# A change to a kernel

A Trainium2 kernel in raw Bass. Each change is traced through the code before it is run; then its result is given, and at the end why.

## The inputs

The reference program's inputs, by name, type and shape:

~~~text
x: float32 [32, 64, 256]
ctx_2048: float32 [32, 64, 256]
g_xattn: float32 [1]
g_ffn: float32 [1]
L0_xattn_gamma: float32 []
L0_ffn_router_weight: float32 [16, 256]
L0_ffn_router_bias: float32 [16]
L0_ffn_gate_up_proj: float32 [16, 256, 512]
L0_ffn_gate_up_proj_bias: float32 [16, 512]
L0_ffn_down_proj: float32 [16, 256, 256]
L0_ffn_down_proj_bias: float32 [16, 256]
~~~

## The kernel

This version passes the check below. Parts that the changes do not touch are left out, as marked.

~~~python
from contextlib import ExitStack
import concourse.bass as bass
from concourse import mybir
F32 = mybir.dt.float32
BF16 = mybir.dt.bfloat16
U32 = mybir.dt.uint32
I32 = mybir.dt.int32
ALU = mybir.AluOpType
ACT = mybir.ActivationFunctionType
AX = mybir.AxisListType
IndexOnAxis = bass.IndirectOffsetOnAxis
P = 128
EPS = 1e-5
ALPHA = 1.702
LIMIT = 7.0
HEADS = 8
TOPK = 4
MROW = 96
MB_PARTS = 3
def flamingo_gated_kernel(nc, x, ctx_in, g_xattn, g_ffn, gamma, router_w, router_b,
                          gate_up, gate_up_b, down, down_b, out):
    NB, CH, L = x.shape
    DH = CH // HEADS
    E, H, F2 = gate_up.shape
    D = F2 // 2
    TOK = NB * CH
    NT = TOK // P
    PAIRS = 2 * HEADS
    HC = H // P
    SCALE = float(DH) ** -0.5
    NPROD = 6
    STK = NPROD * DH
    REGION = P + TOK
    ROWS = E * REGION + P
    YSLOTS = 12
    PW = H + E
    MT = (TOK * TOPK - E) // P + E
    MWORDS = (MT + 5) // 4
    SKIP = 2 * TOK * TOPK
# ... lines 40 to 43 left out
    stacks = nc.dram_tensor("stacks", [NT, 2 * NPROD, P, L], BF16, kind="Internal").ap()
    att_raw = nc.dram_tensor("att_raw", [NB * 2, P, L], F32, kind="Internal").ap()
    rden_dram = nc.dram_tensor("rden_dram", [NB * HEADS, L], F32, kind="Internal").ap()
    xd = nc.dram_tensor("xd", [ROWS, PW], F32, kind="Internal").ap()
    yd = nc.dram_tensor("yd", [TOPK * TOK, H], F32, kind="Internal").ap()
    with ExitStack() as stack:
        def sb(name, shape, dt):
            return stack.enter_context(nc.sbuf_tensor(name, shape, dt))
        def sem(name):
            return stack.enter_context(nc.semaphore(name))
        bank = [stack.enter_context(nc.psum_tensor(f"bank{i}", [P, 512], F32)) for i in range(8)]
        S1, ST = bank[0:2], bank[2:4]
        PV, MVB, HB, RB = bank[4:8]
        GU, XTB, ATB, YB = bank[0:2], bank[2], bank[3], bank[4:6]
        wgu = sb("wgu", [P, E, HC, F2], F32)
        wdn = sb("wdn", [P, E, HC, H], F32)
        xs = sb("xs", [P, NT, L], F32)
# ... lines 61 to 70 left out
        qf = work[:, 5632:5888]
# ... lines 72 to 76 left out
        ysb = work[:, o:o + 4 * H].rearrange("p (s f) -> p s f", s=4)
        o += 4 * H
        xT = work[:, o:o + 2 * H].rearrange("p (s f) -> p s f", s=2)
        o += 2 * H
        actT = work[:, o:o + 2 * D].rearrange("p (s f) -> p s f", s=2)
        o += 2 * D
        gub = work[:, o:o + 2 * F2].rearrange("p (s f two) -> p s f two", s=2, two=2)
        o += 2 * F2
        glu = work[:, o:o + 2 * D].rearrange("p (s f) -> p s f", s=2)
        o += 2 * D
        act = work[:, o:o + 2 * D].rearrange("p (s f) -> p s f", s=2)
        assert o + 2 * D <= 7680
        yk = area[:].rearrange("p (s k f) -> p s k f", s=YSLOTS, k=TOPK)
        st1 = sb("st1", [P, 6], F32)
        mv1 = sb("mv1", [P, 2, 2], F32)
        rs1 = sb("rs1", [P, 2, 2], F32)
        st2 = sb("st2", [P, 6], F32)
        mv2 = sb("mv2", [P, 2, 2], F32)
        rs2 = sb("rs2", [P, 2, 2], F32)
        mx = sb("mx", [P, 2, PAIRS], F32)
        mrem = sb("mrem", [P, 2, PAIRS], F32)
        mpart = sb("mpart", [P, 2, MB_PARTS, PAIRS], BF16)
        mT = sb("mT", [MB_PARTS * PAIRS, 2, P], BF16)
        nat = sb("nat", [P, 2, L], F32)
        den = sb("den", [P, 2, 32], F32)
        rden = sb("rden", [P, 2, 32], F32)
        rdb = sb("rdb", [P, L], F32)
        pay = sb("pay", [P, 2, PW], F32)
        hT = sb("hT", [P, HC, P], F32)
        zpay = sb("zpay", [P, PW], F32)
        wr = sb("wr", [P, HC, E], F32)
        wr_nat = sb("wr_nat", [E, H], F32)
        br = sb("br", [P, E], F32)
        lg = sb("lg", [P, E], F32)
# ... lines 111 to 124 left out
        minus_half = sb("minus_half", [P, 1], F32)
        ident = sb("ident", [P, P], F32)
        identb = sb("identb", [P, P], BF16)
        before = sb("before", [P, P], BF16)
# ... lines 129 to 137 left out
        cnt, tiles_of, ends, begins, base, started, done, held = (sb(n, [P, E], F32) for n in
            ("cnt", "tiles_of", "ends", "begins", "base", "started", "done", "held"))
        cnti = sb("cnti", [P, 2, E], I32)
        sums = work[:, 4096:4096 + E * E].rearrange("p (a e) -> p a e", a=E)
        ntab = sb("ntab", [P, 4], F32)
        etab = sb("etab", [1, 4 * MWORDS + 2], F32)
        word = sb("word", [1, MWORDS], F32)
        tab_row = sb("tab_row", [1, MT], I32)
        tab_word = sb("tab_word", [1, MWORDS], I32)
        idxc = sb("idxc", [P, 4], U32)
        names = """passed x_in small_in w_in bias_in consts gates_ready wr_T wr_ready
            stats1 var1 var2 rstd1 q_ready k1_ready q1_ready kr_ready rem_ready k2_ready q2_ready split_ready stats1_link
            scores scores_T max_ready exp_ready pv_ready mpart_ready mpart_link m_T m_T_copied
            v_T v_T_copied o_copied rden_ready x1_ready x1_link stats2 stats2_link rstd2 h_ready h_T
            h_T_copied logits route_link route1 ranks route2 scattered counts table_link tile_rows_ready tile_rows_T table_ready stacks_set half_set zpay_set late_link late_consts
            x_T x_T_copied gu_ready act_T act_T_copied y_ready y_copied biased gate_ready sig_ready act_link
            act_ready dest_ready wts_link wts_ready exp_w fin_ready rd_out zero_in x_in_next x_in_late setup_link sum_link pow_link""".split()
        S = {n: sem(n) for n in names}
        parts_out = [sem(f"parts_out{i}") for i in range(2)]
        stk_in = [sem(f"stk_in{i}") for i in range(4)]
        mrow_in = [sem(f"mrow_in{i}") for i in range(4)]
        cs_in = [sem(f"cs_in{i}") for i in range(2)]
        cv_in = [sem(f"cv_in{i}") for i in range(2)]
        o_out = sem("o_out")
        nat_in = [sem(f"nat_in{i}") for i in range(2)]
        rdb_in = sem("rdb_in")
        sc_out = [sem(f"sc_out{i}") for i in range(2)]
        xt_in = [sem(f"xt_in{i}") for i in range(4)]
        y_out = [sem(f"y_out{i}") for i in range(4)]
        yk_in = [sem(f"yk_in{i}") for i in range(YSLOTS)]
        fin_out = sem("fin_out")
        class Step:
            def __init__(self, half, odd):
                self.half, self.odd, self.loop = half, odd, not isinstance(half, int)
            def on(self, lag):
                return self.loop or 0 <= 2 * self.half + self.odd - lag < NT
            def tile(self, lag):
                a, odd = divmod(self.odd - lag, 2)
                return 2 * self.half + 2 * a + odd, self.half + a, odd
            def least(self, v, small):
                return self.loop or v >= small
        LAST = NT + 5
        def steps(eng, body):
            for t in range(-2, 6):
                body(Step(t // 2, t % 2))
            with eng.Fori(3, 7) as half:
                body(Step(half, 0))
                body(Step(half, 1))
            for t in range(14, LAST):
                body(Step(t // 2, t % 2))
        def wait(eng, step, s, v):
            if step.least(v, 1):
                eng.wait_ge(s, v)
        def settle(eng):
            eng.sem_inc(S["passed"], 1)
        def chain(eng, s, per, u):
            count = [0]
            def link(ins):
                count[0] += 1
                assert count[0] <= per
                ins.then_inc(s, 1)
                eng.wait_ge(s, u * per + count[0])
            return link
        def chunk_loop(eng, body):
            for i in range(-1, 4):
                body(i // 4, i % 4)
            last = (MT - 1) // 4
            with eng.Fori(1, last) as quarter:
                for r in range(4):
                    body(quarter, r)
            for i in range(4 * last, MT + 2):
                body(i // 4, i % 4)
        def etile(quarter, r, lag):
            a, slot = divmod(r - lag, 4)
            i = 4 * quarter + 4 * a + slot
            return i, quarter + a, slot, (not isinstance(i, int)) or 0 <= i < MT
        def tile_rows(rows, u):
            return rows[bass.ds(P * u, P)].rearrange("(a d) l -> d a l", d=DH)
        def experts_of(eng, quarter):
            held_word = eng.value_load(tab_word[0:1, bass.ds(quarter, 1)], min_val=0, max_val=2 ** 24 - 1)
            return lambda k: (held_word >> (4 * (k + 2))) & (E - 1)
        block = stack.enter_context(nc.Block())
        @block.sync
        def _(sp):
            sp.dma_start(xs[:, 0], tile_rows(x_rows, 0)).then_inc(S["x_in"], 16)
            sp.dma_start(cs[:, 0], tile_rows(ctx_rows, 0)).then_inc(cs_in[0], 16)
            sp.dma_start(xs[:, 1], tile_rows(x_rows, 1)).then_inc(S["x_in"], 16)
            for t in (2, 3):
                sp.dma_start(xs[:, t], tile_rows(x_rows, t)).then_inc(S["x_in_next"], 16)
            sp.dma_start(gates[:, 0:1], g_xattn.rearrange("(a b) -> a b", a=1).to_broadcast([P, 1])).then_inc(S["small_in"], 16)
            sp.dma_start(gates[:, 1:2], g_ffn.rearrange("(a b) -> a b", a=1).to_broadcast([P, 1])).then_inc(S["small_in"], 16)
# ... lines 229 to 231 left out
            def stack_read(s, u, uh, r, b):
                sp.wait_ge(parts_out[r], 48 * (uh + 1))
                settle(sp)
                wait(sp, s, S["scores_T"], PAIRS * (u - 2) + HEADS * (b + 1))
                settle(sp)
                src = stacks[bass.ds(u, 1)].rearrange("o (two i) (d a) l -> (o i d) two a l", two=2, a=PAIRS)
                slot = 2 * r + b
                sp.dma_start(stk[0:STK, slot], src[:, :, HEADS * b:HEADS * (b + 1)]).then_inc(stk_in[slot], 16)
            def bias_load(to, rows, four):
                some = slice(4 * four, 4 * four + 4)
                sp.dma_start(to[:, some], rows[some].unsqueeze(0).to_broadcast([P, 4, rows.shape[1]])).then_inc(S["bias_in"], 16)
            def slot_bias(slot):
                sp.wait_ge(S["scores_T"], HEADS * (2 * NT - 3 + slot))
                bias_load(bias_gu, gate_up_b, slot)
            def body(s):
                t = None if s.loop else 2 * s.half + s.odd
                if s.on(3):
                    u, uh, r = s.tile(3)
# ... lines 250 to 253 left out
                if s.on(0):
                    stack_read(s, *s.tile(0), 1)
                if t == 0:
                    for v in range(4, NT):
                        sp.dma_start(xs[:, v], tile_rows(x_rows, v)).then_inc(S["x_in_late"], 16)
                if s.on(-2) and (s.loop or t > -2):
                    u, uh, r = s.tile(-2)
# ... lines 261 to 265 left out
                if s.on(-1):
                    u, uh, r = s.tile(-1)
# ... lines 268 to 278 left out
                if s.on(3):
                    u, uh, r = s.tile(3)
# ... lines 281 to 286 left out
                if s.on(2):
                    u, uh, r = s.tile(2)
# ... lines 289 to 293 left out
                    sp.dma_start(den[:, r], src[DH].rearrange("a (s i) -> a s i", s=8)).then_inc(nat_in[r], 16)
                    wait(sp, s, S["x1_ready"], u - 1)
                    settle(sp)
                    sp.dma_start(nat[:, r], src[0:DH]).then_inc(nat_in[r], 16)
                if t == NT + 2:
                    slot_bias(3)
                if s.on(-1):
                    if t == -1:
                        sp.wait_ge(S["stacks_set"], 2)
                    stack_read(s, *s.tile(-1), 0)
                if t == NT:
                    bias_load(bias_dn, down_b, 0)
                if s.on(0):
                    expert = s.tile(0)[0]
# ... lines 308 to 313 left out
                if t in range(4):
                    sp.wait_ge(S["zpay_set"], 1)
                    to = xd[4 * t * REGION:4 * (t + 1) * REGION].rearrange("(e r) f -> r e f", e=4)
                    sp.dma_start(to[0:P], zpay[:].unsqueeze(1).to_broadcast([P, 4, PW])).then_inc(S["zero_in"], 16)
                if t == 4:
                    sp.dma_start(xd[E * REGION:ROWS], zpay[:]).then_inc(S["zero_in"], 16)
                if t == NT - 2:
                    bias_load(bias_dn, down_b, 1)
# ... lines 322 to 327 left out
            sp.wait_ge(S["tile_rows_ready"], 1)
            sp.wait_ge(S["zero_in"], 16 * (E // 4 + 1))
            for r in range(2):
                sp.wait_ge(sc_out[r], 16 * TOPK * NT // 2)
            def expert_loads(quarter, r):
                i, iq, slot, on = etile(quarter, r, -1)
                if on:
                    if not isinstance(iq, int) or iq >= 1:
                        sp.wait_ge(S["x_T"], i - 3)
                        sp.wait_ge(S["dest_ready"], i - 3)
                    row = sp.value_load(tab_row[0:1, bass.ds(i, 1)], min_val=0, max_val=ROWS - P)
                    sp.dma_start(xt[:, slot], xd[bass.ds(row, P)]).then_inc(xt_in[slot], 16)
# ... lines 340 to 345 left out
            for u in range(NT):
                sp.wait_ge(S["fin_ready"], u + 1)
                if u + YSLOTS < NT:
                    sp.dma_start(yk[:, u], yv[u + YSLOTS]).then_inc(yk_in[u], 16)
                sp.dma_start(tile_rows(out_rows, u), xs[:, u]).then_inc(fin_out, 16)
            sp.wait_ge(fin_out, 16 * NT)
        @block.gpsimd
        def _(pool):
            nc.gpsimd.memset(minus_half[:], -0.5).then_inc(S["half_set"], 1)
            pool.wait_ge(S["half_set"], 1)
            nc.gpsimd.memset(stk[:, :, 0].bitcast(F32), 0.0).then_inc(S["stacks_set"], 1)
            nc.gpsimd.memset(zpay[:, 0:H], 0.0)
            nc.gpsimd.memset(zpay[:, H:PW].bitcast(U32), SKIP).then_inc(S["zpay_set"], 1)
            def constants():
# ... lines 360 to 369 left out
                nc.gpsimd.iota(iota_i[:, 0], pattern=[[0, TOPK], [1, E]], base=0, channel_multiplier=0)
                nc.gpsimd.iota(iota_i[:, 1], pattern=[[TOK, TOPK], [0, E]], base=0, channel_multiplier=0)
                nc.gpsimd.iota(iota_i[:, 2], pattern=[[0, TOPK], [REGION, E]], base=P, channel_multiplier=0)
                link(nc.gpsimd.iota(tok_i[:], pattern=[[P, NT]], base=0, channel_multiplier=1))
                nc.gpsimd.tensor_copy(iota_f[:], iota_i[:])
                link(nc.gpsimd.tensor_copy(tok_f[:], tok_i[:]))
                nc.gpsimd.tensor_copy(tok_f[:], tok_f[:]).then_inc(S["consts"], 1)
                pool.wait_ge(S["consts"], 1)
                nc.gpsimd.memset(etab[:], 0.0)
                nc.gpsimd.memset(upto[:], 1.0)
                nc.gpsimd.tensor_scalar(minus_row[:], tok_f[:, 0:1], float(-P), float(-P), ALU.mult, ALU.add)
                nc.gpsimd.tensor_copy(tile_no[:], tok_f[:, 0:1]).then_inc(S["late_link"], 1)
                pool.wait_ge(S["late_link"], 1)
                nc.gpsimd.affine_select(out=upto[:], in_=upto[:], compare_op=ALU.is_ge, fill=0.0, base=0,
                                        pattern=[[1, E], [-1, E]], channel_multiplier=0).then_inc(S["late_consts"], 1)
            def rstd(rs, u, r, got, done):
                pool.wait_ge(got, u + 1)
                settle(pool)
                nc.gpsimd.tensor_tensor(rs[:, r, 1:2], rs[:, r, 0:1], minus_half[:], ALU.pow).then_inc(done, 1)
            def max_parts(s, b):
                n = 2 * s.tile(0)[0] + b
                b = b % 2
                pool.wait_ge(S["max_ready"], HEADS * (n + 1))
                link = chain(pool, S["mpart_link"], 3, n)
                wait(pool, s, S["m_T"], n - 1)
                settle(pool)
                link(nc.gpsimd.tensor_copy(mpart[:, b, 0], mx[:, b]))
                link(nc.gpsimd.tensor_tensor(mrem[:, b], mx[:, b], mpart[:, b, 0], ALU.subtract))
                settle(pool)
                link(nc.gpsimd.tensor_copy(mpart[:, b, 1], mrem[:, b]))
                nc.gpsimd.tensor_tensor(mpart[:, b, 2], mrem[:, b], mpart[:, b, 1], ALU.subtract).then_inc(S["mpart_ready"], 1)
            def scatter_rows(s, choices):
                u, uh, r = s.tile(5)
                pool.wait_ge(S["route2"], u + 1)
                settle(pool)
                for k in choices:
                    nc.gpsimd.indirect_dma_start(out=xd, out_offset=IndexOnAxis(slots[:, r, k:k + 1], 0),
                                                 in_=pay[:, r], in_offset=None).then_inc(sc_out[r], 16)
            def body(s):
                t = None if s.loop else 2 * s.half + s.odd
                tail = not s.loop and t > NT
                if t == -1:
                    constants()
                if s.on(1):
                    max_parts(s, -1)
                if s.on(4):
                    u, uh, r = s.tile(4)
                    rstd(rs2, u, r, S["var2"], S["rstd2"])
                if s.on(5):
                    scatter_rows(s, range(TOPK) if tail else (0,))
                if s.on(-2):
                    u, uh, r = s.tile(-2)
                    pool.wait_ge(S["k1_ready"], u + 1)
                    nc.gpsimd.tensor_tensor(kr[:], cs[:, r], parts[:, r, K1], ALU.subtract).then_inc(S["kr_ready"], 1)
                    rstd(rs1, u, r, S["var1"], S["rstd1"])
                if s.on(0):
                    max_parts(s, 0)
                if s.on(3):
                    u, uh, r = s.tile(3)
                    pool.wait_ge(nat_in[r], 32 * (uh + 1))
                    pool.wait_ge(rdb_in, 16 * (u + 1))
                    link = chain(pool, S["x1_link"], 1, u)
                    link(nc.gpsimd.tensor_tensor(nat[:, r], nat[:, r], rdb[:], ALU.mult))
                    nc.gpsimd.tensor_tensor(xs[:, u], xs[:, u], nat[:, r], ALU.add).then_inc(S["x1_ready"], 1)
                if s.on(-2):
                    u, uh, r = s.tile(-2)
                    pool.wait_ge(S["q1_ready"], u + 1)
                    nc.gpsimd.tensor_tensor(qf[:], qf[:], parts[:, r, Q1], ALU.subtract).then_inc(S["rem_ready"], 1)
                if s.on(5) and not tail:
                    scatter_rows(s, (1,))
                if s.on(-2):
                    u, uh, r = s.tile(-2)
                    pool.wait_ge(S["k2_ready"], u + 1)
                    nc.gpsimd.tensor_tensor(parts[:, r, K3], kr[:], parts[:, r, K2], ALU.subtract)
                    pool.wait_ge(S["q2_ready"], u + 1)
                    nc.gpsimd.tensor_tensor(parts[:, r, Q3], qf[:], parts[:, r, Q2], ALU.subtract).then_inc(S["split_ready"], 1)
                if s.on(5) and not tail:
                    scatter_rows(s, (2, 3))
            steps(pool, body)
            def scatter(quarter, r):
                i, iq, slot, on = etile(quarter, r, 2)
                if on:
                    pool.wait_ge(S["y_copied"], i + 1)
                    settle(pool)
                    nc.gpsimd.indirect_dma_start(out=yd, out_offset=IndexOnAxis(idxc[:, slot:slot + 1], 0),
                                                 in_=ysb[:, slot], in_offset=None, bounds_check=TOPK * TOK - 1,
                                                 oob_is_err=False).then_inc(y_out[slot], 16)
            chunk_loop(pool, scatter)
        @block.scalar
        def _(act_e):
            def body(s):
# ... lines 461 to 466 left out
                for b in range(2):
                    for j in range(HEADS):
                        if s.on(1):
                            u = s.tile(1)[0]
                            n = PAIRS * u + HEADS * b + j
                            act_e.wait_ge(S["scores_T"], n + 1)
                            wait(act_e, s, S["pv_ready"], 2 * (2 * u + b - 1) + j // 4 + 1)
                            nc.scalar.activation(prob[:, j], ST[j % 2][:], ACT.Exp, scale=SCALE).then_inc(S["exp_ready"], 1)
                        at = HEADS * b + j
                        if s.on(-2):
                            u, uh, r = s.tile(-2)
                            if at == 5:
                                act_e.wait_ge(cs_in[r], 16 * (uh + 1))
                                wait(act_e, s, parts_out[r], 48 * uh)
                                wait(act_e, s, S["split_ready"], u)
                                nc.scalar.copy(parts[:, r, K1], cs[:, r]).then_inc(S["k1_ready"], 1)
                            if at == 10:
                                act_e.wait_ge(S["q_ready"], u + 1)
                                nc.scalar.copy(parts[:, r, Q1], qf[:]).then_inc(S["q1_ready"], 1)
                            if at == 9:
                                act_e.wait_ge(S["kr_ready"], u + 1)
                                nc.scalar.copy(parts[:, r, K2], kr[:]).then_inc(S["k2_ready"], 1)
                            if at == 13:
                                act_e.wait_ge(S["rem_ready"], u + 1)
                                nc.scalar.copy(parts[:, r, Q2], qf[:]).then_inc(S["q2_ready"], 1)
                        if at == 8 and s.on(0):
                            t, th, r = s.tile(0)
                            act_e.wait_ge(S["v_T"], t + 1)
                            wait(act_e, s, S["pv_ready"], 4 * (t - 1))
                            nc.scalar.copy(vt[:, r, :, :, 0:DH],
                                           HB[:, 0:2 * P].rearrange("p (c j v) -> p c j v", c=2, j=PAIRS)).then_inc(S["v_T_copied"], 1)
                        if j == 3 and (s.on(0) if b else s.on(1)):
                            n = 2 * s.tile(0)[0] + b - 1
                            rm = (b - 1) % 2
                            slot = (2 * s.odd + b - 1) % 4
                            act_e.wait_ge(S["m_T"], n + 1)
                            wait(act_e, s, mrow_in[(slot - 2) % 4], 16 * ((s.half if 2 * s.odd + b - 1 >= 0 else s.half - 1) + (1 if slot >= 2 else 0)))
                            nc.scalar.copy(mT[:, rm], MVB[0:MB_PARTS * PAIRS, 0:P // 2].bitcast(BF16)).then_inc(S["m_T_copied"], 1)
                        if j == 3 and (s.on(1) if b else s.on(2)):
                            n = 2 * s.tile(0)[0] + b - 3
                            act_e.wait_ge(S["pv_ready"], 2 * (n + 1))
                            wait(act_e, s, o_out, 16 * n)
                            nc.scalar.copy(osb[:], PV[:]).then_inc(S["o_copied"], 1)
                        if j == 4:
                            if s.on(0) if b else s.on(1):
                                n = 2 * s.tile(0)[0] + b - 1
# ... lines 513 to 515 left out
                            if s.on(1) if b else s.on(2):
                                n = 2 * s.tile(0)[0] + b - 3
# ... lines 518 to 520 left out
                        if at == 7 and s.on(4):
                            u = s.tile(4)[0]
                            act_e.wait_ge(S["h_T"], u + 1)
                            wait(act_e, s, S["logits"], u)
                            nc.scalar.copy(hT[:], HB[:, 2 * P:4 * P].rearrange("p (c q) -> p c q", c=HC)).then_inc(S["h_T_copied"], 1)
            steps(act_e, body)
            act_e.wait_ge(S["wts_link"], 1)
            nc.scalar.activation(wts[:], wts[:], ACT.Exp).then_inc(S["exp_w"], 1)
            def expert_act(quarter, r):
                i, iq, slot, on = etile(quarter, r, -1)
# ... lines 531 to 536 left out
                if on:
                    act_e.wait_ge(S["gate_ready"], i + 1)
                    if not isinstance(i, int) or i >= 2:
                        act_e.wait_ge(S["act_ready"], i - 1)
                    nc.scalar.activation(glu[:, slot % 2], gub[:, slot % 2, :, 0], ACT.Sigmoid, scale=ALPHA).then_inc(S["sig_ready"], 1)
                i, iq, slot, on = etile(quarter, r, 1)
                if on:
# ... lines 544 to 549 left out
        def _(dve):
            nc.vector.memset(PV[:], 0.0)
            def route(s, at):
                u, uh, r = s.tile(4)
                if s.on(4):
                    done = 10 * u
                    if at == 10:
                        dve.wait_ge(S["logits"], u + 1)
                        nc.vector.tensor_tensor(lg[:], RB[:, 0:E], br[:], ALU.add).then_inc(S["route_link"], 1)
                    if at == 11:
                        dve.wait_ge(S["route_link"], done + 1)
                        settle(dve)
                        nc.vector.max(best[:], lg[:]).then_inc(S["route_link"], 1)
                    if at == 12:
                        dve.wait_ge(S["route_link"], done + 2)
                        nc.vector.tensor_copy(top[:, bass.ds(u, 1)], best[:].unsqueeze(1))
                        nc.vector.max_index(tidx[:], best[:], lg[:]).then_inc(S["route_link"], 1)
                        dve.wait_ge(S["route_link"], done + 3)
                        nc.vector.tensor_copy(tidf[:], tidx[:, 0:TOPK]).then_inc(S["route_link"], 1)
                    if at == 13:
                        dve.wait_ge(S["route_link"], done + 4)
                        nc.vector.tensor_tensor(hot[:], e_iota, tidf[:].unsqueeze(2).to_broadcast([P, TOPK, E]),
                                                ALU.is_equal).then_inc(S["route_link"], 1)
                    if at == 14:
                        dve.wait_ge(S["route_link"], done + 5)
                        with nc.allow_low_precision("counts up to 16"):
                            nc.vector.tensor_reduce(pick[:, r], hot[:].rearrange("p k e -> p e k"), AX.X, ALU.add).then_inc(S["route_link"], 1)
                        nc.vector.tensor_tensor(tmp[:], hot[:], k_base, ALU.mult).then_inc(S["route_link"], 1)
                    if at == 15:
                        dve.wait_ge(S["route_link"], done + 7)
                        nc.vector.tensor_tensor(seen[:, 1 - r], seen[:, r], pick[:, r], ALU.add).then_inc(S["route1"], 1)
                        nc.vector.tensor_reduce(dst[:], tmp[:].rearrange("p k e -> p e k"), AX.X, ALU.add).then_inc(S["route_link"], 1)
                u, uh, r = s.tile(5)
                if s.on(5):
                    done = 10 * u + 8
                    if at == 0:
                        dve.wait_ge(S["route_link"], done)
                        settle(dve)
                        nc.vector.tensor_scalar(pay[:, r, H:PW].bitcast(U32), dst[:], tok_f[:, bass.ds(u, 1)], None, ALU.add)
                    if at == 2:
                        dve.wait_ge(S["ranks"], u + 1)
                        nc.vector.tensor_tensor(slot_base[:], RB[:, E:2 * E], e_region, ALU.add).then_inc(S["route_link"], 1)
                    if at == 3:
                        dve.wait_ge(S["route_link"], done + 1)
                        nc.vector.tensor_tensor(tmp[:], hot[:], slot_base[:].unsqueeze(1).to_broadcast([P, TOPK, E]),
                                                ALU.mult).then_inc(S["route_link"], 1)
                    if at == 4:
                        dve.wait_ge(S["route_link"], done + 2)
                        with nc.allow_low_precision("whole numbers under 2 ** 24"):
                            nc.vector.tensor_reduce(slots[:, r], tmp[:], AX.X, ALU.add).then_inc(S["route2"], 1)
            def body(s):
                if not s.loop and 2 * s.half + s.odd == -1:
                    nc.vector.memset(stk[:, :, 1].bitcast(U32), 0xBF80BF80).then_inc(S["stacks_set"], 1)
                if not s.loop and 2 * s.half + s.odd == 1:
                    dve.wait_ge(S["consts"], 1)
                    dve.wait_ge(S["gates_ready"], 1)
                    nc.vector.tensor_tensor(gates[:, 2:3], gates[:, 0:1], gates[:, 2:3], ALU.mult).then_inc(S["gates_ready"], 1)
                    dve.wait_ge(S["gates_ready"], 2)
                for at in range(PAIRS):
                    b, j = divmod(at, HEADS)
                    if s.on(0):
                        t = s.tile(0)[0]
                        dve.wait_ge(S["scores"], PAIRS * t + at + 1)
                        if j == 0:
                            wait(dve, s, S["mpart_ready"], 2 * t + b - 1)
                        nc.vector.tensor_reduce(mx[:, b, 2 * j:2 * j + 2], S1[j % 2][:].rearrange("p (c l) -> p c l", c=2),
                                                AX.X, ALU.max).then_inc(S["max_ready"], 1)
                    if s.on(4) and at == 0:
                        u, uh, r = s.tile(4)
                        dve.wait_ge(S["x1_ready"], u + 1)
                        nc.vector.bn_stats(st2[:], xs[:, u]).then_inc(S["stats2_link"], 1)
                    if s.on(4) and at == 1:
                        u, uh, r = s.tile(4)
                        dve.wait_ge(S["stats2_link"], u + 1)
                        settle(dve)
                        nc.vector.bn_aggr(mv2[:, r], st2[:]).then_inc(S["stats2"], 1)
                    if s.on(-2) and at == 5:
                        u, uh, r = s.tile(-2)
                        if s.loop or u >= 4:
                            dve.wait_ge(S["x_in_late"], 16 * (NT - 4))
                        elif u >= 2:
                            dve.wait_ge(S["x_in_next"], 32)
                        else:
                            dve.wait_ge(S["x_in"], 32)
                        nc.vector.bn_stats(st1[:], xs[:, u]).then_inc(S["stats1_link"], 1)
                    if s.on(-2) and at == 6:
                        u, uh, r = s.tile(-2)
                        dve.wait_ge(S["stats1_link"], u + 1)
                        settle(dve)
                        nc.vector.bn_aggr(mv1[:, r], st1[:]).then_inc(S["stats1"], 1)
                    if s.on(4) and at == 2:
                        u, uh, r = s.tile(4)
                        dve.wait_ge(S["stats2"], u + 1)
                        nc.vector.tensor_scalar(rs2[:, r, 0:1], mv2[:, r, 1:2], EPS, None, ALU.add).then_inc(S["var2"], 1)
                    if s.on(-2) and at == 7:
                        u, uh, r = s.tile(-2)
                        dve.wait_ge(S["stats1"], u + 1)
                        nc.vector.tensor_scalar(rs1[:, r, 0:1], mv1[:, r, 1:2], EPS, None, ALU.add).then_inc(S["var1"], 1)
                    if s.on(4) and at == 4:
                        u, uh, r = s.tile(4)
                        dve.wait_ge(S["rstd2"], u + 1)
                        wait(dve, s, sc_out[r], 16 * TOPK * uh)
                        nc.vector.tensor_scalar(pay[:, r, 0:H], xs[:, u], mv2[:, r, 0:1], rs2[:, r, 1:2],
                                                ALU.subtract, ALU.mult).then_inc(S["h_ready"], 1)
                    if s.on(-2) and at == 9:
                        u, uh, r = s.tile(-2)
                        dve.wait_ge(S["rstd1"], u + 1)
                        wait(dve, s, S["split_ready"], u)
                        nc.vector.tensor_scalar(qf[:], xs[:, u], mv1[:, r, 0:1], rs1[:, r, 1:2],
                                                ALU.subtract, ALU.mult).then_inc(S["q_ready"], 1)
                    if s.on(2) and at == 13:
                        u, uh, r = s.tile(2)
                        dve.wait_ge(nat_in[r], 32 * (uh + 1))
                        wait(dve, s, S["rd_out"], 16 * (u - 1))
                        nc.vector.reciprocal(rden[:, r], den[:, r]).then_inc(S["pow_link"], 1)
                    if s.on(2) and at == 14:
                        u, uh, r = s.tile(2)
                        dve.wait_ge(S["pow_link"], u + 1)
                        nc.vector.tensor_scalar(rden[:, r], rden[:, r], gates[:, 2:3], None, ALU.mult).then_inc(S["rden_ready"], 1)
                    route(s, at)
            steps(dve, body)
            link = chain(dve, S["table_link"], 21, 0)
            dve.wait_ge(S["counts"], 1)
            dve.wait_ge(S["late_consts"], 1)
            link(nc.vector.tensor_copy(cnt[:], RB[:, 0:E]))
# ... lines 675 to 694 left out
            def tile_of_word(k):
                return etab[:, k:k + 4 * (MWORDS - 1) + 1:4]
            link(nc.vector.scalar_tensor_tensor(word[:], tile_of_word(5), 16.0, tile_of_word(4), ALU.mult, ALU.add))
            for k in (3, 2, 1):
                link(nc.vector.scalar_tensor_tensor(word[:], word[:], 16.0, tile_of_word(k), ALU.mult, ALU.add))
            nc.vector.scalar_tensor_tensor(tab_word[:], word[:], 16.0, tile_of_word(0), ALU.mult, ALU.add).then_inc(S["table_ready"], 1)
            wlink = chain(dve, S["wts_link"], 4, 0)
            wlink(nc.vector.tensor_tensor(wts[:], top[:, :, 0:TOPK], top[:, :, 0:1].to_broadcast([P, NT, TOPK]), ALU.subtract))
            dve.wait_ge(S["exp_w"], 1)
            wlink(nc.vector.tensor_reduce(wsum[:], wts[:], AX.X, ALU.add))
            wlink(nc.vector.reciprocal(wsum[:], wsum[:]))
            wlink(nc.vector.tensor_scalar(wsum[:], wsum[:], gates[:, 1:2], None, ALU.mult))
            nc.vector.tensor_tensor(wts[:], wts[:], wsum[:].unsqueeze(2).to_broadcast([P, NT, TOPK]), ALU.mult).then_inc(S["wts_ready"], 1)
            dve.wait_ge(S["table_ready"], 1)
            dve.wait_ge(S["bias_in"], 128)
            turn = {}
            def expert_dve(quarter, r):
# ... lines 712 to 715 left out
                if on:
                    e = turn["expert"](r)
                    dve.wait_ge(xt_in[slot], 16 * (iq + 1))
                    if not isinstance(i, int) or i >= 4:
                        dve.wait_ge(y_out[slot], 16 * iq)
                    nc.vector.tensor_copy(idxc[:, slot:slot + 1], xt[:, slot, bass.ds(e + H, 1)].bitcast(U32)).then_inc(S["dest_ready"], 1)
                    dve.wait_ge(S["gu_ready"], i + 1)
                    link = chain(dve, S["act_link"], 2, i)
# ... lines 724 to 734 left out
                if on:
                    dve.wait_ge(S["sig_ready"], i + 1)
                    link(nc.vector.tensor_tensor(glu[:, slot % 2], gate, glu[:, slot % 2], ALU.mult))
                    if not isinstance(i, int) or i >= 2:
                        dve.wait_ge(S["act_T"], i - 1)
                    nc.vector.scalar_tensor_tensor(act[:, slot % 2], up, 1.0, glu[:, slot % 2], ALU.add, ALU.mult).then_inc(S["act_ready"], 1)
            chunk_loop(dve, expert_dve)
            for u in range(0, NT, 2):
                for k in range(TOPK):
                    for v in (u, u + 1):
                        if k == 0:
                            dve.wait_ge(yk_in[v % YSLOTS], 16 * (v // YSLOTS + 1))
                        else:
                            dve.wait_ge(S["sum_link"], 3 * u + 2 * (k - 1) + (v - u) + 1)
                        ins = nc.vector.scalar_tensor_tensor(xs[:, v], yk[:, v % YSLOTS, k], wts[:, v, k:k + 1],
                                                             xs[:, v], ALU.mult, ALU.add)
                        ins.then_inc(S["sum_link"] if k < TOPK - 1 else S["fin_ready"], 1)
        @block.tensor
        def _(pe):
# ... lines 754 to 759 left out
            def value_product(s, n, lag, b, quad, c):
                u, uh, r = s.tile(lag)
                if c == 0:
                    pe.wait_ge(S["exp_ready"], HEADS * n + 4 * quad + 4)
                    if quad == 0:
                        wait(pe, s, S["o_copied"], n)
                        pe.wait_ge(S["v_T_copied"], u + 1)
                for jj in range(4):
# ... lines 768 to 773 left out
            def body(s):
                t = s.tile(0)[0]
                for at in range(PAIRS):
                    b, j = divmod(at, HEADS)
                    if s.on(1):
                        u, uh, r = s.tile(1)
                        slot = 2 * r + b
                        n = PAIRS * u + at
                        if j == 0:
                            pe.wait_ge(mrow_in[slot], 16 * (uh + 1))
                        wait(pe, s, S["exp_ready"], n - 1)
                        for c in range(2):
                            ins = nc.tensor.matmul(ST[j % 2][:, c * L:(c + 1) * L],
# ... lines 787 to 789 left out
                    if s.on(0):
                        t, th, r = s.tile(0)
                        slot = 2 * r + b
                        if j == 0:
                            pe.wait_ge(stk_in[slot], 16 * (th + 1))
                        wait(pe, s, S["max_ready"], PAIRS * t + at - 1)
                        for c in range(2):
                            ins = nc.tensor.matmul(S1[j % 2][:, c * L:(c + 1) * L],
# ... lines 798 to 800 left out
                    if at == 0 and s.on(5):
                        u, uh, r = s.tile(5)
                        pe.wait_ge(S["route1"], u + 1)
                        nc.tensor.matmul(RB[:, E:2 * E], before[:], pick[:, r], start=True, stop=False)
                        nc.tensor.matmul(RB[:, E:2 * E], ones[:], seen[:, r], start=False, stop=True).then_inc(S["ranks"], 1)
                    if at == 4 and s.on(0):
                        t, th, r = s.tile(0)
                        pe.wait_ge(cv_in[r], 16 * (th + 1))
                        wait(pe, s, S["v_T_copied"], t)
                        for c in range(2):
                            ins = nc.tensor.transpose(HB[:, c * P:(c + 1) * P], cv[:, r, c * P:(c + 1) * P], ident[:])
                        ins.then_inc(S["v_T"], 1)
                    if j == 3 and (s.on(0) if b else s.on(1)):
                        n = 2 * t + b - 1
                        pe.wait_ge(S["mpart_ready"], n + 1)
                        wait(pe, s, S["m_T_copied"], n)
                        settle(pe)
                        nc.tensor.transpose(MVB[0:MB_PARTS * PAIRS, 0:P // 2].bitcast(BF16),
                                            mpart[:, (b - 1) % 2].rearrange("p s j -> p (s j)"),
                                            identb[:]).then_inc(S["m_T"], 1)
                    if at == 6 and s.on(4):
                        u, uh, r = s.tile(4)
                        pe.wait_ge(S["h_ready"], u + 1)
                        wait(pe, s, S["h_T_copied"], u)
                        for c in range(HC):
                            ins = nc.tensor.transpose(HB[:, (2 + c) * P:(3 + c) * P], pay[:, r, c * P:(c + 1) * P], ident[:])
                        ins.then_inc(S["h_T"], 1)
                    if at == 9 and s.on(4):
                        u = s.tile(4)[0]
                        pe.wait_ge(S["h_T_copied"], u + 1)
                        wait(pe, s, S["route1"], u)
                        for c in range(HC):
                            ins = nc.tensor.matmul(RB[:, 0:E], hT[:, c], wr[:, c], start=(c == 0), stop=(c == HC - 1))
                        ins.then_inc(S["logits"], 1)
                    if j in (1, 2):
                        lag = 1 if b else 2
                        if s.on(lag):
                            value_product(s, 2 * t + b - 3, lag, (b - 3) % 2, 1, j - 1)
                    if j in (5, 6) and s.on(1):
                        value_product(s, 2 * t + b - 2, 1, b, 0, j - 5)
            steps(pe, body)
            pe.wait_ge(S["route2"], NT)
            nc.tensor.matmul(RB[:, 0:E], ones[:], seen[:, NT % 2], start=True, stop=True).then_inc(S["counts"], 1)
            pe.wait_ge(S["tile_rows_T"], 1)
            nc.tensor.transpose(MVB[0:1, 0:MT], ntab[0:MT, 2:3], ident[0:MT, 0:MT])
            nc.tensor.transpose(MVB[0:1, P:P + MT], ntab[0:MT, 3:4], ident[0:MT, 0:MT]).then_inc(S["tile_rows_T"], 1)
            pe.wait_ge(S["table_ready"], 1)
            pe.wait_ge(S["w_in"], 32 * E)
            turn = {}
            def expert_pe(quarter, r):
# ... lines 851 to 881 left out
                if on:
                    pe.wait_ge(S["act_ready"], i + 1)
                    if not isinstance(i, int) or i >= 1:
                        pe.wait_ge(S["act_T_copied"], i)
# ... lines 886 to 889 left out
_INS = ["x", "ctx_2048", "g_xattn", "g_ffn", "L0_xattn_gamma", "L0_ffn_router_weight", "L0_ffn_router_bias",
        "L0_ffn_gate_up_proj", "L0_ffn_gate_up_proj_bias", "L0_ffn_down_proj", "L0_ffn_down_proj_bias"]
def kernel(**inputs):
# ... lines 893 to 897 left out
    for name in _INS:
# ... lines 899 to 902 left out
        args.append(nc.dram_tensor(f"in_{name}", a.shape, mybir.dt.from_np(a.dtype), kind="ExternalInput").ap())
    out = nc.dram_tensor("out_x", inputs["x"].shape, F32, kind="ExternalOutput").ap()
# ... lines 905 to 908 left out
~~~

## The check

Each version is built for the chip and then run in the instruction-level simulator with its race detector on. The run must end, and the outputs must be finite and agree with the reference within bounds. A version can fail by a data race, a semaphore race, a deadlock, NaN or inf, wrong values, a read of memory that it has not written, or a refusal by the build. The simulator fills memory that was never written with NaN and refuses most reads of bytes that still belong to an earlier tile.

## Change 1, to the kernel above

~~~diff
--- before.py
+++ after.py
@@ -89,10 +89,10 @@
         yk = area[:].rearrange("p (s k f) -> p s k f", s=YSLOTS, k=TOPK)
         st1 = sb("st1", [P, 6], F32)
         mv1 = sb("mv1", [P, 2, 2], F32)
-        rs1 = sb("rs1", [P, 2, 2], F32)
+        rs1 = sb("rs1", [P, 2, 3], F32)
         st2 = sb("st2", [P, 6], F32)
         mv2 = sb("mv2", [P, 2, 2], F32)
-        rs2 = sb("rs2", [P, 2, 2], F32)
+        rs2 = sb("rs2", [P, 2, 3], F32)
         mx = sb("mx", [P, 2, PAIRS], F32)
         mrem = sb("mrem", [P, 2, PAIRS], F32)
         mpart = sb("mpart", [P, 2, MB_PARTS, PAIRS], BF16)
@@ -151,7 +151,7 @@
             v_T v_T_copied o_copied rden_ready x1_ready x1_link stats2 stats2_link rstd2 h_ready h_T
             h_T_copied logits route_link route1 ranks route2 scattered counts table_link tile_rows_ready tile_rows_T table_ready stacks_set half_set zpay_set late_link late_consts
             x_T x_T_copied gu_ready act_T act_T_copied y_ready y_copied biased gate_ready sig_ready act_link
-            act_ready dest_ready wts_link wts_ready exp_w fin_ready rd_out zero_in x_in_next x_in_late setup_link sum_link pow_link""".split()
+            act_ready dest_ready wts_link wts_ready exp_w fin_ready rd_out zero_in x_in_next x_in_late setup_link sum_link pow_link rstd1_link rstd2_link""".split()
         S = {n: sem(n) for n in names}
         parts_out = [sem(f"parts_out{i}") for i in range(2)]
         stk_in = [sem(f"stk_in{i}") for i in range(4)]
@@ -382,10 +382,13 @@
                 pool.wait_ge(S["late_link"], 1)
                 nc.gpsimd.affine_select(out=upto[:], in_=upto[:], compare_op=ALU.is_ge, fill=0.0, base=0,
                                         pattern=[[1, E], [-1, E]], channel_multiplier=0).then_inc(S["late_consts"], 1)
-            def rstd(rs, u, r, got, done):
+            def rstd(rs, mv, u, r, got, link, done):
                 pool.wait_ge(got, u + 1)
                 settle(pool)
-                nc.gpsimd.tensor_tensor(rs[:, r, 1:2], rs[:, r, 0:1], minus_half[:], ALU.pow).then_inc(done, 1)
+                nc.gpsimd.tensor_tensor(rs[:, r, 1:2], rs[:, r, 0:1], minus_half[:], ALU.pow).then_inc(link, 1)
+                pool.wait_ge(link, u + 1)
+                settle(pool)
+                nc.gpsimd.tensor_scalar(rs[:, r, 2:3], mv[:, r, 0:1], rs[:, r, 1:2], -1.0, ALU.mult, ALU.mult).then_inc(done, 1)
             def max_parts(s, b):
                 n = 2 * s.tile(0)[0] + b
                 b = b % 2
@@ -414,14 +417,14 @@
                     max_parts(s, -1)
                 if s.on(4):
                     u, uh, r = s.tile(4)
-                    rstd(rs2, u, r, S["var2"], S["rstd2"])
+                    rstd(rs2, mv2, u, r, S["var2"], S["rstd2_link"], S["rstd2"])
                 if s.on(5):
                     scatter_rows(s, range(TOPK) if tail else (0,))
                 if s.on(-2):
                     u, uh, r = s.tile(-2)
                     pool.wait_ge(S["k1_ready"], u + 1)
                     nc.gpsimd.tensor_tensor(kr[:], cs[:, r], parts[:, r, K1], ALU.subtract).then_inc(S["kr_ready"], 1)
-                    rstd(rs1, u, r, S["var1"], S["rstd1"])
+                    rstd(rs1, mv1, u, r, S["var1"], S["rstd1_link"], S["rstd1"])
                 if s.on(0):
                     max_parts(s, 0)
                 if s.on(3):
@@ -480,6 +483,11 @@
                                 wait(act_e, s, parts_out[r], 48 * uh)
                                 wait(act_e, s, S["split_ready"], u)
                                 nc.scalar.copy(parts[:, r, K1], cs[:, r]).then_inc(S["k1_ready"], 1)
+                            if at == 9:
+                                act_e.wait_ge(S["rstd1"], u + 1)
+                                wait(act_e, s, S["split_ready"], u)
+                                nc.scalar.activation(qf[:], xs[:, u], ACT.Identity, scale=rs1[:, r, 1:2],
+                                                     bias=rs1[:, r, 2:3]).then_inc(S["q_ready"], 1)
                             if at == 10:
                                 act_e.wait_ge(S["q_ready"], u + 1)
                                 nc.scalar.copy(parts[:, r, Q1], qf[:]).then_inc(S["q1_ready"], 1)
@@ -489,6 +497,12 @@
                             if at == 13:
                                 act_e.wait_ge(S["rem_ready"], u + 1)
                                 nc.scalar.copy(parts[:, r, Q2], qf[:]).then_inc(S["q2_ready"], 1)
+                        if at == 4 and s.on(4):
+                            u, uh, r = s.tile(4)
+                            act_e.wait_ge(S["rstd2"], u + 1)
+                            wait(act_e, s, sc_out[r], 16 * TOPK * uh)
+                            nc.scalar.activation(pay[:, r, 0:H], xs[:, u], ACT.Identity, scale=rs2[:, r, 1:2],
+                                                 bias=rs2[:, r, 2:3]).then_inc(S["h_ready"], 1)
                         if at == 8 and s.on(0):
                             t, th, r = s.tile(0)
                             act_e.wait_ge(S["v_T"], t + 1)
@@ -645,18 +659,6 @@
                         u, uh, r = s.tile(-2)
                         dve.wait_ge(S["stats1"], u + 1)
                         nc.vector.tensor_scalar(rs1[:, r, 0:1], mv1[:, r, 1:2], EPS, None, ALU.add).then_inc(S["var1"], 1)
-                    if s.on(4) and at == 4:
-                        u, uh, r = s.tile(4)
-                        dve.wait_ge(S["rstd2"], u + 1)
-                        wait(dve, s, sc_out[r], 16 * TOPK * uh)
-                        nc.vector.tensor_scalar(pay[:, r, 0:H], xs[:, u], mv2[:, r, 0:1], rs2[:, r, 1:2],
-                                                ALU.subtract, ALU.mult).then_inc(S["h_ready"], 1)
-                    if s.on(-2) and at == 9:
-                        u, uh, r = s.tile(-2)
-                        dve.wait_ge(S["rstd1"], u + 1)
-                        wait(dve, s, S["split_ready"], u)
-                        nc.vector.tensor_scalar(qf[:], xs[:, u], mv1[:, r, 0:1], rs1[:, r, 1:2],
-                                                ALU.subtract, ALU.mult).then_inc(S["q_ready"], 1)
                     if s.on(2) and at == 13:
                         u, uh, r = s.tile(2)
                         dve.wait_ge(nat_in[r], 32 * (uh + 1))
@@ -829,6 +831,7 @@
                         u = s.tile(4)[0]
                         pe.wait_ge(S["h_T_copied"], u + 1)
                         wait(pe, s, S["route1"], u)
+                        wait(pe, s, S["route_link"], 10 * u - 1)
                         for c in range(HC):
                             ins = nc.tensor.matmul(RB[:, 0:E], hT[:, c], wr[:, c], start=(c == 0), stop=(c == HC - 1))
                         ins.then_inc(S["logits"], 1)
~~~

### Trace

1. The diff by hunk.
 - `rs1`, `rs2` grow from `[P, 2, 2]` to `[P, 2, 3]`: 8 bytes more per partition each.
 - Two semaphores, `rstd1_link` and `rstd2_link`, are added.
 - `rstd` on gpsimd gains a second instruction that writes `rs[:, r, 2:3]` from `mv[:, r, 0:1]` and `rs[:, r, 1:2]`; `done` moves to it.
 - Both calls pass `mv1`/`mv2` and the links.
 - Scalar gets `qf` at `at == 9` (lag -2) and `pay[:, r, 0:H]` at `at == 4` (lag 4).
 - Vector loses those two blocks, with their waits on `rstd2`, `sc_out[r]`, `rstd1`, `split_ready`.
 - Tensor gains a wait on `route_link` for `10 * u - 1` before the logits matmuls into `RB`.

2. Operands and values. The pool `tensor_scalar` takes an SBUF input, an fp32 `[P, 1]` scalar and an immediate; no PSUM is touched. It gives -mean·rstd. `ACT.Identity` with that bias gives x·rstd - mean·rstd, the old normalisation apart from rounding. The Trainium skill states that ACTIVATE computes func(scale·in + bias), with per-partition pointer operands, and budgets identity at 1 ULP. Space grows by 16 bytes.

3. Pool's own read after write: the pow increments `link`, then `pool.wait_ge(link, u + 1)` precedes the read of `rs[:, r, 1:2]`. One increment per tile: tile 0 waits 1, tile 7 waits 8. Is `mv1` written before pool reads it? Vector waits `stats1` for u+1 before the instruction that raises `var1`, and `rstd` waits `var1`. Likewise `stats2`, then `var2`.

4. May vector overwrite `mv1[:, r]` for tile u+2 while pool still reads it for u? The removed `rstd1` wait would have covered this. Tile u+2 is aggregated at step T = u, at 6. By then vector has waited `scores` for tile u, `PAIRS * t + at + 1`. Those scores need `stk_in`, whose load waits `parts_out[r]` for `48 * (uh + 1)`. The writes out of `parts` are in left-out lines, but all three of a tile's transfers are counted, so the Q part is included; it follows `q_ready`, hence `rstd1`. At T = 0 the overwrite is for tile 2, and tile 0's scores are already waited. The chain also covers `rs1[:, r, 0:1]` at 7, and pool's later writes of columns 1 and 2 through `var1`.

5. The same question for `mv2`/`rs2`. Tile u+2 is handled at step u+6. At step u+4, at 10, vector waits `logits` for u+1. Logits follow `h_T_copied`, `h_T`, `h_ready`; scalar raises `h_ready` after waiting `rstd2`. So pool's reads and scalar's read of `rs2` are done. The `logits` wait closes it, also in the tail.

6. `qf`. Scalar writes it after `split_ready` reaches u, so pool's `Q3` read of the previous tile is done, and pool waited `q2_ready` before that. Scalar then waits `q_ready` for u+1 at 10 before copying it to `Q1`. Only scalar's new instruction raises `q_ready` now. `xs[:, u]` reached SBUF before `bn_stats`, ordered through `var1` and `rstd1`. Pool's later add into `xs[:, u]` at lag 3 needs that tile's attention output, which needs its scores, after `qf`.

7. `pay` and `slots`: vector no longer waits `sc_out`, yet it writes `pay[:, r, H:PW]` at lag 5, at 0, and `slots[:, r]` at 4. Can those overtake tile u-2's scatter DMAs? Scalar waits `sc_out[r]` for `16 * TOPK * uh`: for u = 6, uh = 3, 192 = all scatters of tiles 0, 2, 4. Then come `h_ready`, `h_T`, `h_T_copied`, `logits`, and vector's routing up to `done` = 10u+8. Both vector writes follow that. Tile u's own scatters follow `route2`, itself after `h_ready`, so no later increment can help meet that wait, and scatter sees the scalar-written columns through the same chain.

8. `RB`: formerly vector raised `h_ready` at 4, after reading `RB[:, E:2*E]` at 2 for tile u-1, which held PE's logits write away from that read. That order went with the move. The new wait replaces it. Increments per tile: at 10 one, 11 one, 12 two, 13 one, 14 two, 15 one: 8; then 9 at lag 5 at 2, and 10 at 3. The `slot_base` read of tile u-1 is therefore count 10(u-1)+9 = 10u-1, exactly the awaited value. For u = 0 it is -1 and skipped; u = 1 waits 9; u = 7 waits 69. Only vector raises it, in order. The previous `RB[:, 0:E]` read is covered by `route1`. The next rank matmul waits `route1`, raised after this tile's logits are read. No PSUM collision on the bank.

9. `HB`: h transposes at 6 write while scalar might copy the V part? In a step with h, scalar's V copy is at 8, after scalar waited `h_T` at 7, and the next V transpose waits `v_T_copied`. That holds whichever engine raises `h_ready`.

10. Cycles, middle step T. Scalar at 4 waits `rstd2` of T-4: pool needs its step T-1 finished and `max_parts(s, -1)`. That step needs `q2_ready` from scalar step T-1 at 13, already past, and `x1` of T-4, whose output DMA n = 2T-7 left scalar at step T-2. `var2` needs vector at 2, hence scores at 2; PE gets there with exps scalar issued before at 4. `sc_out` needs tile T-6's scatters, all issued in pool's step T-1.
 The left-out DMAs at `j == 4` now sit behind this wait. The printed `j == 4` counters are n = 2T-1 and 2T-3; mrow for 2T-1 is needed by PE only at 8, and neither feeds `rstd2` of T-4.

11. Scalar at 9 waits `rstd1` of T+2. Pool reaches it after `k1_ready` (scalar at 5), `route2` of T-5 (vector at 4) and `var1` (vector at 7). Vector at 7 needs PE at 7, which needs `h_ready` from scalar at 4. `split_ready` closes in pool's step T-1. At T = -2, pool has set `minus_half` and no scores are needed. In the tail, lag -2 is off and pool issues all four scatters for t > NT. The new `route_link` wait at PE 9 needs vector at 3 at most. No cycle appears.

12. Weighing. Every wait that left vector is reached again through `logits` or through the scores. The riskiest access is the logits write into `RB` against the `slot_base` read, closed by `wait(pe, s, S["route_link"], 10 * u - 1)`. Next is the `mv1` overwrite, closed by the `scores` wait, partly through left-out DMA lines. The forecast is that the version passes.

Verdict before the run: it passes the check (chance of passing: 88 in 100).

### Result

The version passed the check.

## Why change 1 passed

A near version failed with a data race:

~~~text
PsumBankConflict: PSUM bank conflict (core 0): PE WRITE(bank7) and the earlier DVE READ(bank7) both use PSUM bank 7, partitions 0-31, and nothing orders them: the earlier instruction is DVE instruction #540 and engine PE is only synchronized with DVE instructions through #539.
Prior Instruction I-3846 : DVE TensorTensor wait:S[ranks]>=12 out=[dt.float32@slot_base_set:[[16, 128], [1, 16]]] in=[dt.float32@bank7_set+16:[[512, 128], [1, 16]], dt.float32@iota_f_set+128:[[192, 128], [1, 16]]] op=AluOpType.add  update:S[route_link]++1
[cut]
~~~

From that version to this one:

~~~diff
--- before.py
+++ after.py
@@ -832,4 +832,5 @@
                         pe.wait_ge(S["h_T_copied"], u + 1)
                         wait(pe, s, S["route1"], u)
+                        wait(pe, s, S["route_link"], 10 * u - 1)
                         for c in range(HC):
                             ins = nc.tensor.matmul(RB[:, 0:E], hT[:, c], wr[:, c], start=(c == 0), stop=(c == HC - 1))
~~~

The tightest place is bank 7, `RB`. Vector reads `RB[:, E:2*E]` into `slot_base` for tile u-1 at 2, and PE writes the logits of tile u into `RB[:, 0:E]` at 9 of the same step. Before the change, vector itself raised `h_ready` at 4, after that read. Now scalar raises it, and its link back to vector is `rstd2`, through `var2`. `route` is called last in each pass, so `var2` is raised at 2 just before the read. While lag 0 is on, PE's wait on `max_ready` at 9, for `PAIRS * t + 8`, still covers vector's maxima through 7 and so the read at 2; in the steps after the last scores only the link through `var2` is left.

The added `wait(pe, s, S["route_link"], 10 * u - 1)` restores the order: each tile gives 8 increments at lag 4, the read gives the 9th, and 10(u-1)+9 = 10u-1.

The near version differs by that line alone. Its message names the `slot_base` read, `wait:S[ranks]>=12`, so tile 11, as instruction #540, with PE ordered only through #539. Counting the printed vector instructions with `NT` taken as 16, #540 is the read at 2 of step 16, the first step without scores, and #539 is `var2`. The PE write is then tile 12's logits, whose wait would have been 119 = 10·11+9.

The deciding rule is in the Trainium skill: two engines on one PSUM bank and quadrant collide even at different columns. The message applies it to bank 7, partitions 0-31.

On a chip. No chip run of this version is shown, and a pass in the simulator leaves that open.

The trace in hindsight. Step 8 decided it: it found the order that left with `h_ready` and counted 10u-1 to the read itself. One sentence in it is too broad: "That order went with the move" holds only in the steps without scores, since `max_ready` still orders the write after the read in the others. Step 4 inferred the writes out of `parts` from left-out lines, and step 10 the place of the output DMAs at `j == 4`; the pass settles both for the check, as it does the search for cycles in steps 10 and 11. Step 8 did not name how near the remaining path comes, through `var2` one instruction before the read.

To carry over. When an instruction that raises a semaphore moves to another engine, list the earlier reads of the old engine that the increment also ordered, by PSUM bank rather than by column, and count the replacement wait to the read itself.
